# A change to a kernel

A Trainium2 kernel in raw Bass. Each change is traced through the code before it is run; then its result is given, and at the end why.

## The inputs

From the reference program:

~~~python
kernel_name = 'mk_xattn_ffn_d1_seqx_r4_57e658'
~~~

The reference program's inputs, by name, type and shape:

~~~text
x: float32 [4, 512, 256]
ctx_1024: float32 [4, 1601, 256]
L0_xattn_Wq: float32 [256, 256]
L0_xattn_bq: float32 [256]
L0_xattn_Wk: float32 [256, 256]
L0_xattn_bk: float32 [256]
L0_xattn_Wv: float32 [256, 256]
L0_xattn_bv: float32 [256]
L0_xattn_Wo: float32 [256, 256]
L0_xattn_bo: float32 [256]
L0_ffn_gate_w: float32 [8, 256]
L0_ffn_w_up: float32 [8, 768, 256]
L0_ffn_w_down: float32 [8, 256, 384]
L0_ffn_sg_gate: float32 [384, 256]
L0_ffn_sg_up: float32 [384, 256]
L0_ffn_sg_down: float32 [256, 384]
~~~

## The kernel

This version passes the check below. Parts that the changes do not touch are left out, as marked.

~~~python
from contextlib import ExitStack
import concourse.bass as bass
from concourse import mybir
P = 128
F32 = mybir.dt.float32
F32R = mybir.dt.float32r
BF16 = mybir.dt.bfloat16
I32 = mybir.dt.int32
ALU = mybir.AluOpType
ACT = mybir.ActivationFunctionType
AX = mybir.AxisListType
NUM_HEADS = 16
# ... lines 13 to 15 left out
DMA = 16
def build(nc, x, ctxT, wqT, bq, wkT, bk, wvT, bv, woT, bo, gwT, wupT, wdnT, sgT, suT, sdT, out):
    B, S, D = x.shape
    H = NUM_HEADS
    DK = D // H
# ... lines 21 to 23 left out
    C = D // P
    QT = S // P
    N = B * S
    T = N // P
    E = gwT.shape[1]
    HALF = sgT.shape[1]
    M = HALF // P
    TOP_K = 2
    NT = (TOP_K * N + E * (P - 1)) // P
    NT += 1 - NT % 2
    N_SHARED_1 = B - 1
    Z = NT // (4 * (B - 1) + 1)
    assert NT == Z * (4 * (B - 1) + 1) and M == B - 1
    SCALE = float(DK) ** -0.5
    Q_PART = (0, 0, 1, 1, 0, 2)
    K_PART = (0, 1, 0, 1, 2, 0)
    ROWS = DK * len(Q_PART)
    assert S == 512 and D == 256 and H == 2 * HH and ROWS == 96
    with ExitStack() as ctx:
        def sb(name, shape, dt=F32):
# ... lines 44 to 51 stand in the diff
        xs_all = sb("x_res", [P, T, D])
        wdn = sb("w_down", [P, M, E * D])
        wsg = sb("w_sg", [P, C, HALF])
        wsu = sb("w_su", [P, C, HALF])
        wsd = sb("w_sd", [P, M, D])
        gw = sb("gate_w", [P, C, E])
        ident = sb("ident", [P, P])
        identb = sb("identb", [P, P], BF16)
        maskb = sb("maskb", [P, P], BF16)
        beforeb = sb("beforeb", [P, P], BF16)
        onesb = sb("onesb", [P, P], BF16)
# ... lines 63 to 68 stand in the diff
        st_c = sb("st_c", [P, T])
        mean = sb("mean", [P, T])
        rstd = sb("rstd", [P, T])
        std = sb("std", [P, T])
        credit = sb("credit", [P, 4])
        KB = 256
# ... lines 75 to 81 stand in the diff
        ROUTER = 10 * KB
        with nc.sbuf_tensor("router", [P, ROUTER], F32) as router:
            pass
        wup_hi = sb("wup_hi", [P, C, E * 2 * HALF], F32R)
        with nc.sbuf_tensor("wup", [P, C, E * 2 * HALF], F32) as wup:
            pass
        wup_lo = sb("wup_lo", [P, C, E * 2 * HALF], F32R)
        region, size, used = [attention], [REGION], [0]
        def part(words):
            lo = used[0]
            used[0] += words
            assert used[0] <= size[0], used[0] / KB
            return region[0][:, lo:lo + words]
        def parts_of(tensor, words):
            region[0], size[0], used[0] = tensor, words, 0
        xnT = part(C * N).rearrange("p (c n) -> p c n", c=C)
        cT = part(C * N).rearrange("p (c n) -> p c n", c=C)
        pT_at = [sum(HG * (S - P * j) for j in range(k)) for k in range(QT + 1)]
        pT_all = part(pT_at[QT])
        pT = [pT_all[:, pT_at[k]:pT_at[k + 1]].rearrange("p (h q) -> p h q", h=HG) for k in range(QT)]
        qstack = part(2 * HH * S // 2).bitcast(BF16).rearrange("p (a h n) -> p a h n", a=2, h=HH)
        kstack = part(2 * HH * S // 2).bitcast(BF16).rearrange("p (a h n) -> p a h n", a=2, h=HH)
        val = part(2 * S).rearrange("p (a n) -> p a n", a=2)
        rem = part(2 * S).rearrange("p (a n) -> p a n", a=2)
        parts = part(2 * 3 * S // 2).bitcast(BF16).rearrange("p (a i n) -> p a i n", a=2, i=3)
        mneg = part(QT * HG).rearrange("p (k h) -> p k h", k=QT)
        mrem = part(QT * HG).rearrange("p (k h) -> p k h", k=QT)
        mparts = part(QT * 3 * HG // 2).bitcast(BF16).rearrange("p (k i h) -> p k i h", k=QT, i=3)
        mrows = part(S // 2).bitcast(BF16)
        vaug = part(QT * H * 32).rearrange("p (k h w) -> p k h w", k=QT, h=H)
        oT = part(NG * S).rearrange("p (g n) -> p g n", g=NG)
        attn = part(QT * D).rearrange("p (k d) -> p k d", k=QT)
        attnT = part(C * S).rearrange("p (c n) -> p c n", c=C)
        cV = part(C * S).rearrange("p (c n) -> p c n", c=C)
        wq = part(C * D).rearrange("p (c n) -> p c n", c=C)
        wk = part(C * D).rearrange("p (c n) -> p c n", c=C)
        wv = part(C * D).rearrange("p (c n) -> p c n", c=C)
        wo = part(C * D).rearrange("p (c n) -> p c n", c=C)
        bv_bc = part(D)
        bo_bc = part(D)
# ... lines 122 to 131 stand in the diff
        TE = T * E
        parts_of(moe, C * N)
        e_x = part(2 * D).rearrange("p (a d) -> p a d", a=2)
        e_sg = part(2 * HALF).rearrange("p (a d) -> p a d", a=2)
        e_h = part(2 * HALF).rearrange("p (a d) -> p a d", a=2)
# ... lines 137 to 145 stand in the diff
        lg, io, io8, oh1, oh2, ra, rb, rslot = (te() for _ in range(8))
        selb = part(TE // 2).bitcast(BF16).rearrange("p (t e) -> p t e", e=E)
        m1, m2, i1, i2, dl, ex, sm = (part(T) for _ in range(7))
        k128 = part(E * T).rearrange("p (e k) -> p e k", e=E)
        upto = part(E * E).rearrange("p (a b) -> p a b", a=E)
        tot, tiles_of, ends, base = (part(E) for _ in range(4))
        ee = part(E * E).rearrange("p (a b) -> p a b", a=E)
        tio = part(NT * E).rearrange("p (t e) -> p t e", e=E)
        tcmp = part(NT * E).rearrange("p (t e) -> p t e", e=E)
        tnum = part(NT)
        slotf = part(TOP_K * T).rearrange("p (k t) -> p k t", k=TOP_K)
        ld_x = [sem(f"ld_x{b}") for b in range(B)]
# ... lines 158 to 164 stand in the diff
            ("val_ready", "part1_ready", "rem_ready", "part2_ready", "parts_ready"))
        rows_in = [sem("rows_in0"), sem("rows_in1")]
        max_ready, mpart_step, mparts_ready, max_in = (sem(n) for n in
            ("max_ready", "mpart_step", "mparts_ready", "max_in"))
        bo_added = sem("bo_added")
        pv_full, pv_free = sem("pv_full"), sem("pv_free")
        a_full, a_free, b_full, b_free = sem("a_full"), sem("a_free"), sem("b_full"), sem("b_free")
        p_masked, rc_ready, mask_turn = sem("p_masked"), sem("rc_ready"), sem("mask_turn")
        lt_full, lt_read, lg_read, logits_full, route, d_ready, ex_ready, sel_ready, rank_full, slots_ready = (sem(n) for n in
            ("lt_full", "lt_read", "lg_read", "logits_full", "route", "d_ready", "ex_ready", "sel_ready", "rank_full", "slots_ready"))
# ... lines 175 to 180 stand in the diff
            ("e_xt", "e_xTr", "e_up", "e_sgr", "e_hr", "e_ht", "e_hTr", "e_yf", "e_yr"))
        y_in = [sem(f"y_in{i}") for i in range(NYB)]
        comb1, comb2, stored = sem("comb1"), sem("comb2"), sem("stored")
        def heads_in_pair(k):
            return max(2, min(HG, 1024 // ((k + 1) * P)) & ~1)
        def heads_in_bank(k):
            return 1 if k < 2 else min(HG, 512 // (S - k * P))
        R_JOBS = [(k, h, heads_in_pair(k)) for k in range(QT - 1, -1, -1) for h in range(0, HG, heads_in_pair(k))]
        A_GRP = len(R_JOBS)
        A_PRO = 3 + 2 * A_GRP
        A_PER = NG * A_GRP + 2 + 2 + 1 + 1
        A_ALL = A_PRO + B * A_PER - 2 * A_GRP - 3
        S_JOBS = [(k, h, heads_in_bank(k)) for k in range(QT) for h in range(0, HG, heads_in_bank(k))]
        S_N = len(S_JOBS)
        B_SLOT = S_N + 1
        SLOT = [("R", 0), ("PV", 0), ("R", 1), ("PV", 1), ("R", 2),
                ("S", 0), ("R", 3), ("S", 1), ("R", 4), ("S", 2), ("S", 3), ("R", 5), ("S", 4), ("S", 5),
                ("S", 6), ("S", 7), ("PV", 2), ("PV", 3), ("S", 8), ("MAX", 0), ("S", 9), ("S", 10)]
        LOGITS_IN = [A[:, 0, :], A[:, 1, :], pv_bank, A[:, 0, :]]
        assert A_ALL % 2 == 0
        MAX_AT = 9
        assert [n for kind, n in SLOT if kind == "R"] == list(range(A_GRP))
        assert [n for kind, n in SLOT if kind == "S"] == list(range(S_N))
# ... lines 204 to 224 left out
        def _(sp):
            x_t = x.rearrange("b (k p) d -> b p k d", p=P)
            def load_x(b):
                sp.dma_start(xs_all[:, b * QT:(b + 1) * QT, :], x_t[b]).then_inc(ld_x[b], DMA)
            def load_ctx(b, done):
                sp.dma_start(cT[:, :, b * S:(b + 1) * S],
                             ctxT[b].rearrange("(c p) n -> p c n", p=P)[:, :, 0:S]).then_inc(done, DMA)
            load_x(0)
            sp.dma_start(wk, wkT.rearrange("(c p) n -> p c n", p=P)).then_inc(ld_k, DMA)
            load_ctx(0, ld_k)
            sp.dma_start(wq, wqT.rearrange("(c p) n -> p c n", p=P)).then_inc(ld_q, DMA)
            sp.dma_start(bqc, bq).then_inc(ld_q, DMA)
            sp.dma_start(bkc, bk).then_inc(ld_q, DMA)
            load_x(1)
            sp.dma_start(wv, wvT.rearrange("(c p) n -> p c n", p=P)).then_inc(ld_v, DMA)
            sp.dma_start(bv_bc, bv.partition_broadcast(P)).then_inc(ld_v, DMA)
            for b in range(2, B):
                load_x(b)
            for b in range(1, B):
                load_ctx(b, ld_ctx)
            sp.dma_start(wo, woT.rearrange("(c p) n -> p c n", p=P)).then_inc(ld_o, DMA)
            sp.dma_start(bo_bc, bo.partition_broadcast(P)).then_inc(ld_o, DMA)
            def stack(half, u):
                for a, (dst, order) in enumerate(((qstack, Q_PART), (kstack, K_PART))):
                    sp.wait_ge(parts_ready, 2 * u + a + 1)
                    for j, part_of in enumerate(order):
                        sp.dma_start(dst[DK * j:DK * (j + 1), half, :, :],
                                     parts[:, a, part_of, :]).then_inc(rows_in[half], DMA)
            def max_rows(g, n):
                sp.wait_ge(b_free, n + 1)
                h = g % 2 * HG
                sp.dma_start(qstack[ROWS:ROWS + 3, g // 2, h:h + HG, :], mrows[0:3 * HG, :]).then_inc(max_in, DMA)
            stack(0, 0)
# ... lines 258 to 264 stand in the diff
                n_b = B_ATT + b * B_PER
                if not final:
                    sp.wait_ge(a_full, A_PRO + b * A_PER - 1)
                    sp.dma_start(cV, ctxT[bass.ds(b + 1, 1)].rearrange("o (c p) n -> p (o c) n", p=P)[:, :, 0:S]
                                 ).then_inc(ld_cv, DMA)
                max_rows(2, n_b + MAX_AT)
                if not final:
                    zero_rows(4 * b + 1)
                    sp.wait_ge(b_full, n_b + B_SLOT)
                    stack(0, 2 * b + 2)
                max_rows(3, n_b + B_SLOT + MAX_AT)
                if final:
                    for w, w_dram in ((wsg, sgT), (wsu, suT), (wsd, sdT), (gw, gwT)):
                        sp.dma_start(w[:], w_dram.rearrange("(c p) n -> p c n", p=P)).then_inc(ld_moe, DMA)
                else:
                    zero_rows(4 * b + 2)
                    zero_rows(4 * b + 3)
                    max_rows(0, n_b + 2 * B_SLOT + MAX_AT)
                    zero_rows(4 * b + 4)
                    sp.wait_ge(b_full, n_b + 3 * B_SLOT)
                    stack(1, 2 * b + 3)
# ... lines 286 to 292 stand in the diff
                batch(b, False)
            batch(B - 1, True)
            sp.wait_ge(a_free, A_ALL)
# ... lines 296 to 322 stand in the diff
            g = nc.gpsimd
            g.memset(ident[:], 0.0).then_inc(pads, 1)
            pool.wait_ge(pads, 1)
            g.affine_select(out=ident[:], in_=ident[:], compare_op=ALU.not_equal, fill=1.0, base=0,
                            pattern=[[-1, P]], channel_multiplier=1).then_inc(consts, 1)
            g.memset(identb[:], 0.0).then_inc(pads, 1)
            g.memset(maskb[:], 0.0).then_inc(pads, 1)
            g.memset(beforeb[:], 0.0).then_inc(pads, 1)
            g.memset(onesb[:], 1.0).then_inc(pads, 1)
            pool.wait_ge(pads, 5)
            g.affine_select(out=identb[:], in_=identb[:], compare_op=ALU.not_equal, fill=1.0, base=0,
                            pattern=[[-1, P]], channel_multiplier=1).then_inc(consts, 1)
            g.affine_select(out=maskb[:], in_=maskb[:], compare_op=ALU.is_ge, fill=MASKED, base=0,
                            pattern=[[-1, P]], channel_multiplier=1).then_inc(consts, 1)
            g.affine_select(out=beforeb[:], in_=beforeb[:], compare_op=ALU.is_ge, fill=1.0, base=0,
                            pattern=[[-1, P]], channel_multiplier=1).then_inc(consts, 1)
            pool.wait_ge(consts, 4)
            g.memset(kstack[ROWS:P], 1.0).then_inc(fills, 1)
# ... lines 341 to 350 stand in the diff
                            bo_bc.rearrange("p (o d) -> p o d", o=1).to_broadcast([P, T, D]),
                            ALU.add).then_inc(bo_added, 1)
            def pool_turn(signal, count):
                pool.wait_ge(signal, count)
                pool.sem_inc(mask_turn)
            def remainders(u):
                for a in range(2):
                    pool_turn(part1_ready, 2 * u + a + 1)
                    g.tensor_tensor(rem[:, a, :], val[:, a, :], parts[:, a, 0, :], ALU.subtract).then_inc(rem_ready, 1)
            def part3(u):
                for a in range(2):
                    pool_turn(part2_ready, 2 * u + a + 1)
                    g.tensor_tensor(parts[:, a, 2, :], rem[:, a, :], parts[:, a, 1, :],
                                    ALU.subtract).then_inc(parts_ready, 1)
            def mask_group(n, last=False, split=None):
                if split is not None:
                    remainders(split)
                for k in range(QT):
                    if k == 2 and split is not None:
                        part3(split)
                    jobs = sum(job[0] <= k for job in S_JOBS)
                    pool_turn(b_free, n + jobs + (1 if jobs > MAX_AT and not last else 0))
                    diag = pT[k][:, :, 0:P]
                    g.affine_select(out=diag, in_=diag, compare_op=ALU.is_ge, fill=0.0, base=0,
                                    pattern=[[0, HG], [1, P]], channel_multiplier=-1).then_inc(p_masked, 1)
            mask_group(B_GRP0)
            with pool.Fori(0, B - 1) as b:
                for s in range(NG):
                    mask_group(B_ATT + b * B_PER + s * B_SLOT, split={0: 2 * b + 2, 2: 2 * b + 3}.get(s))
            for s in range(NG - 1):
                mask_group(B_ATT + (B - 1) * B_PER + s * B_SLOT, last=s == NG - 2)
            pool.wait_ge(a_free, A_ALL)
            g.iota(io, [[0, T], [1, E]], base=0, channel_multiplier=0,
                   allow_small_or_imprecise_dtypes=True).then_inc(rconsts, 1)
            g.iota(io8, [[0, T], [1, E]], base=E, channel_multiplier=0,
                   allow_small_or_imprecise_dtypes=True).then_inc(rconsts, 1)
            g.iota(k128, [[0, E], [P, T]], base=0, channel_multiplier=0,
                   allow_small_or_imprecise_dtypes=True).then_inc(rconsts, 1)
            g.iota(tio, [[1, NT], [0, E]], base=0, channel_multiplier=0,
                   allow_small_or_imprecise_dtypes=True).then_inc(rconsts, 1)
            g.memset(upto, 1.0).then_inc(rconsts, 1)
# ... lines 392 to 412 stand in the diff
            def ln_transposes(b):
                pe.wait_ge(xs_ready, b + 1)
                for c in range(C):
                    for j in range(QT):
                        last = tr(Bk[:, 2 * LN_PAIR[b] + c, j * P:(j + 1) * P],
                                  xs[b % 2][:, j, c * P:(c + 1) * P], ident[:])
                last.then_inc(b_full, 1)
            def rowmax_scores(g, j, n, par):
                pe.wait_ge(a_free, n - 1)
                k, h0, heads = R_JOBS[j]
                w = (k + 1) * P
                in_bank = heads // 2 if k else HG
                for i in range(heads):
                    h = g % 2 * HG + h0 + i
                    dst = pair(A, par)[:, i // in_bank, i % in_bank * w:(i % in_bank + 1) * w]
                    mm(dst, qstack[0:ROWS, g // 2, h, k * P:w], kstack[0:ROWS, g // 2, h, 0:w],
                       start=True, stop=False)
                    last = mm(dst[:, k * P:w], identb[:], maskb[:], start=False, stop=True)
                last.then_inc(a_full, 1)
# ... lines 432 to 439 left out
            def scoresT(g, j, n, par):
                pe.wait_ge(b_free, n - 2)
                k, h0, heads = S_JOBS[j]
                w = S - k * P
                for i in range(heads):
                    h = g % 2 * HG + h0 + i
                    last = mm(bank(par)[:, i * w:(i + 1) * w], kstack[0:ROWS + 3, g // 2, h, k * P:(k + 1) * P],
                              qstack[0:ROWS + 3, g // 2, h, k * P:S], start=True, stop=True)
                last.then_inc(b_full, 1)
            def probs_v(g, count, k):
# ... lines 450 to 452 left out
                for h in range(HG):
                    last = mm(pv_bank[32 * h:32 * h + 32, k * P:S], vaug[:, k, HG * g + h, :],
# ... lines 455 to 457 left out
            def project_v(n, par, b, src=cV, tiles=range(QT)):
                if tiles[0] == 0:
                    pe.wait_ge(a_free, n - 1)
                    if src is cV:
                        pe.wait_ge(ld_cv, DMA * b)
                for k in tiles:
                    for c in range(C):
                        last = mm(pair(A, par)[:, k // 2, (k % 2) * D:(k % 2 + 1) * D],
# ... lines 466 to 468 left out
            def project(par, a, half, b):
                w, src = ((wq, xnT), (wk, cT))[a]
                for c in range(C):
                    last = mm(pair(A, par)[:, a, :], w[:, c, half * P:(half + 1) * P],
                              src[:, c, bass.ds(b * S, S)], start=c == 0, stop=c == C - 1)
# ... lines 474 to 477 left out
            pe.wait_ge(consts, 1)
# ... lines 479 to 485 left out
            pe.wait_ge(consts, 4)
            pe.wait_ge(fills, 3)
# ... lines 488 to 498 left out
            def slot(g, count, n_b, par_b, rows=None, projection=None, wait_rows=None,
# ... lines 500 to 506 left out
                for kind, j in SLOT:
                    if kind == "R" and rows:
                        rowmax_scores((g + 1) % NG, j, rows[0] + at + j, rows[1] + at + j)
                    elif kind == "PV" and pv:
                        probs_v((g - 1) % NG, count - 1, j)
                    elif kind == "S":
# ... lines 513 to 516 left out
                    elif kind == "MAX" and rows:
# ... lines 518 to 521 left out
            def ln2_transposes(b):
                pe.wait_ge(xs_ready, B + b + 1)
                for c in range(C):
                    n = B_LN2[b] + c
                    pe.wait_ge(b_free, n - 2)
                    for j in range(QT):
                        last = tr(bank(n)[:, j * P:(j + 1) * P], xn2[:, b * QT + j, c * P:(c + 1) * P], ident[:])
                    last.then_inc(b_full, 1)
            def logits(b):
# ... lines 531 to 535 left out
                for c in range(C):
                    last = mm(LOGITS_IN[b][0:E, :], gw[:, c, :], xn2T[:, c, b * S:(b + 1) * S],
# ... lines 538 to 545 left out
            def batch(b, final):
# ... lines 547 to 555 left out
                for g in range(1, NG):
# ... lines 557 to 561 left out
                    if rows is not None:
                        jobs = A_GRP + (projection is not None)
# ... lines 564 to 604 left out
                for k in range(QT):
                    for c in range(C):
                        last = mm(pair(A, par_a)[:, k // 2, (k % 2) * D:(k % 2 + 1) * D],
# ... lines 608 to 611 left out
            with pe.Fori(0, B - 1) as b:
# ... lines 613 to 615 left out
            def shared_up(b, lo=0, hi=M):
                for m in range(lo, hi):
                    for w, dst in zip((wsg, wsu), gu[m]):
                        for c in range(C):
                            last = mm(dst, w[:, c, m * P:(m + 1) * P], xn2T[:, c, bass.ds(b * S, S)],
                                      start=c == 0, stop=c == C - 1)
                    last.then_inc(s_up, 1)
            def shared_down(b):
                pe.wait_ge(s_yfree, b + 1)
                for m in range(M):
                    pe.wait_ge(s_h, b * M + m + 1)
                    for j in range(QT):
                        last = mm(Bk[:, 2 + j // 2, (j % 2) * D:(j % 2 + 1) * D], sg[:, m, j * P:(j + 1) * P],
# ... lines 629 to 644 left out
            for s in range(1, T):
                mm(rank[:, s:T, :], onesb[:], selb[:, 0:T - s, :], start=False, stop=s == T - 1,
                   skip_group_check=True)
            for t in range(T):
                last = mm(Bk[:, 3, 0:E], onesb[:], selb[:, t, :], start=t == 0, stop=t == T - 1)
            last.then_inc(rank_full, 1)
            shared_up(0, 1)
            pe.wait_ge(slots_ready, TOP_K)
# ... lines 653 to 656 left out
            def rows_t(a):
                for c in range(C):
                    last = tr(Bk[:, 0, c * P:(c + 1) * P], e_x[:, a, c * P:(c + 1) * P], ident[:])
                last.then_inc(e_xt, 1)
            def expert(t):
                return pe.value_load(expert_of[0:1, bass.ds(t, 1)], min_val=0, max_val=E - 1)
            def up(t, a, e):
                pe.wait_ge(e_xTr, t + 1)
                for i in range(2):
                    for c in range(C):
                        cols = bass.ds(e * (2 * HALF) + i * HALF, HALF)
# ... lines 668 to 677 left out
            def down(t, a, e, load=None):
                pe.wait_ge(e_hTr, t + 1)
                pe.wait_ge(e_yr, t + 1)
                for m in range(M):
                    last = mm(Bk[:, 2, 0:D], e_hT[:, a, m, :], wdn[:, m, bass.ds(e * D, D)],
                              start=m == 0, stop=m == M - 1)
                    if m == 1 and load is not None:
                        e_next = expert(load)
                last.then_inc(e_yf, 1)
                return e_next if load is not None else None
            pe.wait_ge(up_lo, SPLITS)
            pe.wait_ge(kept, 1)
            pe.wait_ge(e_in[0], DMA)
            rows_t(0)
            pe.wait_ge(e_in[1], DMA)
# ... lines 693 to 698 left out
            pe.wait_ge(e_in[0], 2 * DMA)
            rows_t(0)
            up(2, 0, expert(2))
            with pe.Fori(0, (NT - 3) // 2) as i:
                t = 2 * i + 1
                for a in (1, 0):
# ... lines 705 to 707 left out
                    pe.wait_ge(e_in[a], DMA * (i + (2 if a else 3)))
# ... lines 709 to 712 left out
            e_last = [expert(t) for t in range(NT - 3, NT)]
            pe.wait_ge(e_hTr, NT - 2)
            hidden_t(NT - 2, 1)
            down(NT - 3, 0, e_last[0])
            pe.wait_ge(e_hTr, NT - 1)
            hidden_t(NT - 1, 0)
            down(NT - 2, 1, e_last[1])
            down(NT - 1, 0, e_last[2])
            pe.wait_ge(e_hTr, NT)
            pe.wait_ge(e_yr, NT + 1)
# ... lines 723 to 726 left out
        def _(act):
# ... lines 728 to 732 left out
            def part1(u, n, w):
                if w is not None:
# ... lines 735 to 742 left out
            def ln_copy(b):
                act.wait_ge(b_full, LN_JOB[b] + 1)
                copy(xnT[:, :, b * S:(b + 1) * S], pair(Bk, LN_PAIR[b])).then_inc(b_free, 1)
# ... lines 746 to 748 left out
            deviations(1, QT, T)
# ... lines 750 to 754 left out
            def exps(n, par, pv=None, rows=True, split=None):
                for j, (k, h, heads) in enumerate(S_JOBS):
# ... lines 757 to 762 left out
                    nc.scalar.activation(pT[k][:, h:h + heads, :], bank(par)[:, 0:heads * (S - k * P)],
                                         ACT.Exp).then_inc(b_free, 1)
                    n, par = n + 1, par + 1
                    if split is not None and (k, h + heads) == (1, HG):
                        part2(split)
                return n, par
            def ln2_copies(b):
                for c in range(C):
                    n = B_LN2[b] + c
                    act.wait_ge(b_full, n + 1)
                    copy(xn2T[:, c, b * S:(b + 1) * S], bank(n)).then_inc(b_free, 1)
# ... lines 774 to 776 left out
            def batch(b, final):
# ... lines 778 to 787 left out
                if final:
                    deviations(2, 0, T - QT)
# ... lines 790 to 805 left out
            with act.Fori(0, B - 1) as b:
# ... lines 807 to 814 left out
            deviations(3, T - QT, T)
# ... lines 816 to 848 left out
            with act.Fori(0, (NT - 3) // 2) as i:
# ... lines 850 to 856 left out
            hidden_t(NT - 2, 1)
            hidden_t(NT - 1, 0)
# ... lines 859 to 861 left out
        def _(dve):
            v = nc.vector
            def moments(i, lo, hi, seen):
# ... lines 865 to 867 left out
                v.tensor_tensor(mean_, me, mo, ALU.add).then_inc(ln_step, 1)
                v.tensor_tensor(c, qe, qo, ALU.add).then_inc(ln_step, 1)
                v.tensor_tensor(a, me, mo, ALU.subtract).then_inc(ln_step, 1)
                dve.wait_ge(ln_step, 5 * i + 3)
                v.scalar_tensor_tensor(out=a, in0=a, scalar=0.25, in1=a, op0=ALU.mult,
                                       op1=ALU.mult).then_inc(ln_step, 1)
                v.tensor_scalar(mean_, mean_, 0.5, None, ALU.mult).then_inc(mean_done, 1)
                v.tensor_scalar(c, c, 1.0 / D, EPS, ALU.mult, ALU.add).then_inc(mean_done, 1)
                dve.wait_ge(ln_step, 5 * i + 4)
                dve.wait_ge(mean_done, 3 * i + 2)
                v.tensor_tensor(a, a, c, ALU.add).then_inc(ln_step, 1)
# ... lines 879 to 881 left out
            def normalised(b, dst):
                for j in range(QT):
                    t = b * QT + j
                    last = v.tensor_scalar(dst(j), xs_all[:, bass.ds(t, 1), :], mean[:, bass.ds(t, 1)],
                                           rstd[:, bass.ds(t, 1)], ALU.subtract, ALU.mult)
# ... lines 887 to 891 left out
            def values(n, half, par):
                dve.wait_ge(a_full, n + 1)
                for a, (bias, scale) in enumerate(((bqc, SCALE), (bkc, 1.0))):
                    last = v.tensor_scalar(val[:, a, :], pair(A, par)[:, a, :], bias[:, half:half + 1], scale,
                                           ALU.add, ALU.mult)
# ... lines 897 to 914 left out
            def add_v(n, par):
                dve.wait_ge(a_full, n + 1)
                vv = pair(A, par).rearrange("p a (k h i) -> p (a k) h i", k=2, h=H)
                bb = bv_bc.rearrange("p (o h i) -> p o h i", o=1, h=H).to_broadcast([P, QT, H, DK])
                v.tensor_tensor(vaug[:, :, :, 0:DK], vv, bb, ALU.add).then_inc(a_free, 1)
            dve.wait_ge(fills, 3)
# ... lines 921 to 924 left out
            moments(1, QT, T, T)
# ... lines 926 to 960 left out
            def batch(b, final):
# ... lines 962 to 973 left out
                if final:
                    moments(2, 0, T - QT, 2 * T - QT)
                    normalised(0, ln2_row(0)).then_inc(xs_ready, 1)
                    normalised(1, ln2_row(1)).then_inc(xs_ready, 1)
                for i in range(2):
                    dve.wait_ge(a_full, n + 1)
                    o = pair(A, par).rearrange("p k (h w) -> p k h w", w=32)
                    rci = rc[:, 2 * i:2 * i + 2, :]
                    v.reciprocal(rci, o[:, :, :, DK]).then_inc(rc_ready, 1)
                    dve.wait_ge(rc_ready, 2 * b + i + 1)
                    v.tensor_tensor(attn[:, 2 * i:2 * i + 2, :].rearrange("p k (h i) -> p k h i", h=H),
                                    o[:, :, :, 0:DK],
                                    rci.rearrange("p k (h o) -> p k h o", o=1).to_broadcast([P, 2, H, DK]),
                                    ALU.mult).then_inc(a_free, 1)
                    n, par = n + 1, par + 1
                if not final:
                    add_v(n, par)
                    n, par = n + 1, par + 1
                if final:
                    normalised(2, ln2_row(2)).then_inc(xs_ready, 1)
                dve.wait_ge(a_full, n + 1)
                rows = xs_all[:, bass.ds(b * QT, QT), :]
                v.tensor_tensor(rows, pair(A, par).rearrange("p a (k d) -> p (a k) d", k=2), rows,
                                ALU.add).then_inc(a_free, 1)
                dve.wait_ge(a_free, n + 1)
                for j in range(QT):
# ... lines 1000 to 1006 stand in the diff
            batch(B - 1, True)
            moments(3, T - QT, T, 2 * T)
            normalised(3, ln2_row(3)).then_inc(xs_ready, 1)
            steps = [0]
            def link(ins):
                steps[0] += 1
                ins.then_inc(route, 1)
                dve.wait_ge(route, steps[0])
            def over_e(col):
                return col.rearrange("p (t o) -> p t o", o=1).to_broadcast([P, T, E])
            dve.wait_ge(logits_full, 1)
            dve.wait_ge(rconsts, 6)
            v.tensor_copy(lg, A[:, 2, 0:TE].rearrange("p (t e) -> p t e", e=E)).then_inc(lg_read, 1)
            dve.wait_ge(lg_read, 1)
            def shared_h(b, m):
                dve.wait_ge(s_sg, b * M + m + 1)
                up_ = (A[:, 1, :], A[:, 3, :], Bk[:, 1, :])[m]
                v.tensor_tensor(sg[:, m, :], up_, sg[:, m, :], ALU.mult).then_inc(s_h, 1)
            def shared_y(b):
                dve.wait_ge(s_y, b + 1)
                rows = xs_all[:, bass.ds(b * QT, QT), :]
                v.tensor_tensor(rows, Bk[:, 2:4, :].rearrange("p a (k d) -> p (a k) d", k=2), rows,
                                ALU.add).then_inc(s_yfree, 1)
            link(v.tensor_reduce(m1, lg, AX.X, ALU.max))
            link(v.tensor_tensor(ra, lg, over_e(m1), ALU.is_equal))
            link(v.scalar_tensor_tensor(out=ra, in0=ra, scalar=-float(E), in1=io8, op0=ALU.mult, op1=ALU.add))
            link(v.tensor_reduce(i1, ra, AX.X, ALU.min))
            link(v.tensor_tensor(oh1, io, over_e(i1), ALU.is_equal))
            link(v.scalar_tensor_tensor(out=rb, in0=oh1, scalar=LOWEST, in1=lg, op0=ALU.mult, op1=ALU.add))
            link(v.tensor_reduce(m2, rb, AX.X, ALU.max))
            link(v.tensor_tensor(ra, rb, over_e(m2), ALU.is_equal))
            link(v.scalar_tensor_tensor(out=ra, in0=ra, scalar=-float(E), in1=io8, op0=ALU.mult, op1=ALU.add))
# ... lines 1039 to 1044 stand in the diff
            link(v.tensor_tensor(k128, tot.rearrange("p (e o) -> p e o", o=1).to_broadcast([P, E, T]), k128,
                                 ALU.is_gt))
            link(v.tensor_reduce(tiles_of, k128, AX.X, ALU.add))
            link(v.tensor_tensor(ee, tiles_of.rearrange("p (o e) -> p o e", o=1).to_broadcast([P, E, E]), upto,
                                 ALU.mult))
            link(v.tensor_reduce(ends, ee, AX.X, ALU.add))
            link(v.tensor_tensor(base, ends, tiles_of, ALU.subtract))
            link(v.scalar_tensor_tensor(
                out=rslot, in0=base.rearrange("p (o e) -> p o e", o=1).to_broadcast([P, T, E]), scalar=float(P),
                in1=Bk[:, 2, 0:TE].rearrange("p (t e) -> p t e", e=E), op0=ALU.mult, op1=ALU.add))
# ... lines 1055 to 1061 stand in the diff
                v.tensor_copy(slots[:, k, :], slotf[:, k, :]).then_inc(slots_ready, 1)
            dve.wait_ge(ex_ready, 1)
            link(v.tensor_scalar(sm, ex, 1.0, None, ALU.add))
            link(v.reciprocal(wts[:, 0, :], sm))
            v.tensor_tensor(wts[:, 1, :], ex, wts[:, 0, :], ALU.mult).then_inc(wts_ready, 1)
            for b in range(N_SHARED_1):
                for m in range(M):
                    shared_h(b, m)
                shared_y(b)
                for i in SPLIT_AT[b]:
                    dve.wait_ge(up_hi, i + 1)
                    v.tensor_tensor(piece(wup_lo, i), piece(wup, i), piece(wup_hi, i),
                                    ALU.subtract).then_inc(up_lo, 1)
            def rows_lo(t, a):
                dve.wait_ge(e_xhi, t + 1)
                v.tensor_tensor(e_xT_lo[:, a], Bk[:, 0, 0:C * P].rearrange("p (c n) -> p c n", c=C),
                                e_xT_hi[:, a], ALU.subtract).then_inc(e_xTr, 1)
# ... lines 1079 to 1087 stand in the diff
            hidden(0, 0)
# ... lines 1089 to 1112 stand in the diff
                for m in range(M):
                    shared_h(b, m)
                    combine(t)
                    combine(t + 1)
                    t += 2
                shared_y(b)
            dve.wait_ge(s_yfree, B + 1)
            for t in range(t, T):
                combine(t)
def kernel(x, ctx_1024, L0_xattn_Wq, L0_xattn_bq, L0_xattn_Wk, L0_xattn_bk, L0_xattn_Wv, L0_xattn_bv,
           L0_xattn_Wo, L0_xattn_bo, L0_ffn_gate_w, L0_ffn_w_up, L0_ffn_w_down, L0_ffn_sg_gate,
           L0_ffn_sg_up, L0_ffn_sg_down):
    import numpy as np
    import concourse.bacc as bacc
    from concourse.bass_utils import run_bass_kernel_spmd
    def by_half(a):
        return np.transpose(np.reshape(a, (-1, 2, NUM_HEADS // 2, a.shape[-1] // NUM_HEADS)),
                            (0, 1, 3, 2)).reshape(-1, a.shape[-1])
    arrays = {
# ... lines 1132 to 1146 left out
    aps = {k: nc.dram_tensor(f"in_{k}", a.shape, mybir.dt.from_np(a.dtype), kind="ExternalInput").ap()
           for k, a in arrays.items()}
    out = nc.dram_tensor("out", x.shape, mybir.dt.from_np(np.dtype(x.dtype)), kind="ExternalOutput").ap()
# ... lines 1150 to 1152 left out
~~~

## The check

Each version is built for the chip and then run in the instruction-level simulator with its race detector on. The run must end, and the outputs must be finite and agree with the reference within bounds. A version can fail by a data race, a semaphore race, a deadlock, NaN or inf, wrong values, a read of memory that it has not written, or a refusal by the build. The simulator fills memory that was never written with NaN and refuses most reads of bytes that still belong to an earlier tile.

## Change 1, to the kernel above

~~~diff
--- before.py
+++ after.py
@@ -44,8 +44,9 @@
             return ctx.enter_context(nc.sbuf_tensor(name, shape, dt))
         def sem(name):
             return ctx.enter_context(nc.semaphore(name))
-        xg = nc.dram_tensor("x_by_slot", (NT * P, D), F32, kind="Internal").ap()
-        yg = nc.dram_tensor("y_by_slot", (NT * P, D), F32, kind="Internal").ap()
+        XW = D + 2
+        xg = nc.dram_tensor("x_by_slot", (NT * P, XW), F32, kind="Internal").ap()
+        yc = nc.dram_tensor("y_by_choice", (3 * N + P, D), F32, kind="Internal").ap()
         A = ctx.enter_context(nc.psum_tensor("set_a", [P, 4, 512], F32))
         Bk = ctx.enter_context(nc.psum_tensor("set_b", [P, 4, 512], F32))
         pv_bank = Bk[:, 3, :]
@@ -63,6 +64,10 @@
         slots = sb("slots", [P, TOP_K, T], I32)
         wts = sb("wts", [P, TOP_K, T])
         expert_of = sb("expert_of", [P, NT], I32)
+        expert_f = sb("expert_f", [P, NT])
+        e_who = sb("e_who", [P, 2, 2])
+        e_second = sb("e_second", [P, 2])
+        e_dst = sb("e_dst", [P, 2], I32)
         stats = sb("stats", [P, T, 6])
         st_a = sb("st_a", [P, T])
         st_b = sb("st_b", [P, T])
@@ -75,7 +80,7 @@
         REGION = 140 * KB
         with nc.sbuf_tensor("attention", [P, REGION], F32) as attention:
             pass
-        MOE = 38 * KB
+        MOE = 39 * KB
         moe = sb("moe", [P, MOE])
         e_xT_hi = sb("e_xT_hi", [P, 2, C, P], F32R)
         e_xT_lo = sb("e_xT_lo", [P, 2, C, P], F32R)
@@ -122,10 +127,10 @@
         rc = part(QT * H).rearrange("p (k h) -> p k h", k=QT)
         bqc = part(2)
         bkc = part(2)
-        zeros = part(D)
+        zeros = part(XW)
         xs = [attn, attnT.rearrange("p c (k d) -> p (c k) d", d=D)]
         parts_of(moe, MOE)
-        xn2 = part(T * D).rearrange("p (t d) -> p t d", t=T)
+        xn2 = part(T * XW).rearrange("p (t d) -> p t d", t=T)
         xn2T = part(C * N).rearrange("p (c n) -> p c n", c=C)
         sg = part(M * S).rearrange("p (m n) -> p m n", m=M)
         lgT = [sg[0:E, b % M, :] for b in range(B)]
@@ -137,9 +142,8 @@
         e_hT = part(2 * M * P).rearrange("p (a c n) -> p a c n", a=2, c=M)
         e_y = part(2 * D).rearrange("p (a d) -> p a d", a=2)
         NYB = 4
-        yb = xn2T[:, 0, 0:3 * S].rearrange("p (k n) -> p k n", k=3 * S // D)
-        yb = [[yb[:, 2 * a + k, :] for k in range(TOP_K)] for a in range(3)]
-        yb += [[xn2T[:, 1, k * D:(k + 1) * D] for k in range(TOP_K)]]
+        yb = [xn2T[:, 0, a * S:(a + 1) * S].rearrange("p (k d) -> p k d", k=TOP_K) for a in range(3)]
+        yb += [xn2T[:, 1, 0:S].rearrange("p (k d) -> p k d", k=TOP_K)]
         parts_of(router, ROUTER)
         def te():
             return part(TE).rearrange("p (t e) -> p t e", e=E)
@@ -158,7 +162,7 @@
         ld_k, ld_q, ld_ctx, ld_v, ld_o, ld_cv, ld_moe, ld_up = (sem(n) for n in
             ("ld_k", "ld_q", "ld_ctx", "ld_v", "ld_o", "ld_cv", "ld_moe", "ld_up"))
         zero_ready, xg_zeroed = sem("zero_ready"), sem("xg_zeroed")
-        consts, pads, fills = sem("consts"), sem("pads"), sem("fills")
+        consts, pads, fills, pad_rows = sem("consts"), sem("pads"), sem("fills"), sem("pad_rows")
         st_done, ln_step, std_ready, xs_ready = sem("st_done"), sem("ln_step"), sem("std_ready"), sem("xs_ready")
         mean_done, kept, xnT_ready = sem("mean_done"), sem("kept"), sem("xnT_ready")
         val_ready, part1_ready, rem_ready, part2_ready, parts_ready = (sem(n) for n in
@@ -175,6 +179,8 @@
         rconsts, scattered = sem("rconsts"), sem("scattered")
         s_up, s_sg, s_h, s_y, s_yfree = (sem(n) for n in ("s_up", "s_sg", "s_h", "s_y", "s_yfree"))
         e_in = [sem("e_in0"), sem("e_in1")]
+        who_in = [sem("who_in0"), sem("who_in1")]
+        second, dst_ready = sem("second"), sem("dst_ready")
         e_out = [sem("e_out0"), sem("e_out1")]
         up_hi, up_lo, wts_ready, e_xhi = (sem(n) for n in ("up_hi", "up_lo", "wts_ready", "e_xhi"))
         e_xt, e_xTr, e_up, e_sgr, e_hr, e_ht, e_hTr, e_yf, e_yr = (sem(n) for n in
@@ -258,7 +264,7 @@
             stack(1, 1)
             def zero_rows(piece):
                 sp.dma_start(xg[bass.ds(piece * Z * P, Z * P), :].rearrange("(t p) d -> p t d", p=P),
-                             zeros.rearrange("p (o d) -> p o d", o=1).to_broadcast([P, Z, D])
+                             zeros.rearrange("p (o d) -> p o d", o=1).to_broadcast([P, Z, XW])
                              ).then_inc(xg_zeroed, DMA)
             max_rows(0, MAX_0)
             def batch(b, final):
@@ -286,7 +292,7 @@
                     max_rows(1, n_b + 3 * B_SLOT + MAX_AT)
                     sp.dma_start(wdn[:, bass.ds(b, 1), :], wdnT[bass.ds(b * P, P)].rearrange("p (o n) -> p o n", o=1)
                                  ).then_inc(ld_moe, DMA)
-            sp.wait_ge(fills, 2)
+            sp.wait_ge(pad_rows, 1)
             zero_rows(0)
             max_rows(1, B_GRP0 + MAX_AT)
             with sp.Fori(0, B - 1) as b:
@@ -296,27 +302,37 @@
             for c in range(C):
                 sp.dma_start(wup[:, c, :], wupT[c * P:(c + 1) * P]).then_inc(ld_up, DMA)
             xg_t = xg.rearrange("(t p) d -> t p d", p=P)
-            yg_t = yg.rearrange("(t p) d -> t p d", p=P)
             sp.wait_ge(scattered, DMA * TOP_K * T)
             for a in range(2):
-                sp.dma_start(e_x[:, a, :], xg_t[a]).then_inc(e_in[a], DMA)
+                sp.dma_start(e_x[:, a, :], xg_t[a][:, 0:D]).then_inc(e_in[a], DMA)
+            for a in range(2):
+                sp.dma_start(e_who[:, a, :], xg_t[a][:, D:XW]).then_inc(who_in[a], DMA)
             for t in range(2, 5):
                 sp.wait_ge(e_xt, t - 1)
-                sp.dma_start(e_x[:, t % 2, :], xg_t[t]).then_inc(e_in[t % 2], DMA)
+                sp.dma_start(e_x[:, t % 2, :], xg_t[t][:, 0:D]).then_inc(e_in[t % 2], DMA)
             with sp.Fori(0, (NT - 5) // 2) as i:
                 for a in (1, 0):
                     t = 2 * i + (1 if a else 2)
                     sp.wait_ge(e_xt, t + 3)
-                    sp.dma_start(e_x[:, a, :], xg[bass.ds((t + 4) * P, P), :]).then_inc(e_in[a], DMA)
-                    sp.wait_ge(e_yr, t + 1)
-                    sp.dma_start(yg[bass.ds((t - 1) * P, P), :], e_y[:, 1 - a, :]).then_inc(e_out[1 - a], DMA)
-            for t in range(NT - 5, NT):
-                sp.wait_ge(e_yr, t + 2)
-                sp.dma_start(yg_t[t], e_y[:, t % 2, :]).then_inc(e_out[t % 2], DMA)
+                    sp.dma_start(e_x[:, a, :], xg[bass.ds((t + 4) * P, P), 0:D]).then_inc(e_in[a], DMA)
+                    sp.wait_ge(dst_ready, t)
+                    sp.dma_start(e_who[:, 1 - a, :], xg[bass.ds((t + 1) * P, P), D:XW]).then_inc(who_in[1 - a], DMA)
+            for t in range(NT - 3, NT):
+                sp.wait_ge(dst_ready, t - 1)
+                sp.dma_start(e_who[:, t % 2, :], xg_t[t][:, D:XW]).then_inc(who_in[t % 2], DMA)
+            def results_in(t):
+                sp.dma_start(yb[t % NYB], yc[0:TOP_K * N].rearrange("(k t p) d -> t p k d", k=TOP_K, p=P)[t]
+                             ).then_inc(y_in[t % NYB], DMA)
+            for a in range(2):
+                sp.wait_ge(e_out[a], DMA * ((NT - a + 1) // 2))
             o_t = out.rearrange("b (k p) d -> (b k) p d", p=P)
+            for t in range(NYB):
+                results_in(t)
             for t in range(T):
                 sp.wait_ge(comb2, t + 1)
                 sp.dma_start(o_t[t], xs_all[:, t, :]).then_inc(stored, DMA)
+                if t + NYB < T:
+                    results_in(t + NYB)
             sp.wait_ge(stored, DMA * T)
         @block.gpsimd
         def _(pool):
@@ -341,10 +357,11 @@
             pool.wait_ge(fills, 1)
             g.memset(zeros, 0.0).then_inc(fills, 1)
             g.memset(vaug, 1.0).then_inc(fills, 1)
+            pool.wait_ge(fills, 2)
+            g.iota(zeros[:, D:D + 1], [[0, 1]], base=2 * N, channel_multiplier=1,
+                   allow_small_or_imprecise_dtypes=True).then_inc(pad_rows, 1)
             g.memset(credit[:, 0:1], 0.0).then_inc(s_yfree, 1)
             g.memset(credit[:, 1:2], 0.0).then_inc(e_yr, 1)
-            g.memset(credit[:, 2:3], 0.0).then_inc(e_out[0], DMA)
-            g.memset(credit[:, 3:4], 0.0).then_inc(e_out[1], DMA)
             pool.wait_ge(ld_o, DMA * 2)
             pool.wait_ge(xs_ready, B)
             g.tensor_tensor(xs_all[:], xs_all[:],
@@ -392,21 +409,24 @@
             pool.wait_ge(rconsts, 5)
             g.affine_select(out=upto, in_=upto, compare_op=ALU.is_ge, fill=0.0, base=0,
                             pattern=[[1, E], [-1, E]], channel_multiplier=0).then_inc(rconsts, 1)
+            g.iota(xn2[:, :, D:D + 1], [[P, T], [0, 1]], base=0, channel_multiplier=1,
+                   allow_small_or_imprecise_dtypes=True).then_inc(rconsts, 1)
+            pool.wait_ge(rconsts, 7)
             pool.wait_ge(xg_zeroed, DMA * (NT // Z))
             pool.wait_ge(slots_ready, TOP_K)
             for t in range(T):
                 for k in range(TOP_K):
                     g.indirect_dma_start(xg, bass.IndirectOffsetOnAxis(slots[:, k, t:t + 1], 0),
                                          xn2[:, t, :], None).then_inc(scattered, DMA)
-            for a in range(2):
-                pool.wait_ge(e_out[a], DMA * ((NT - a + 1) // 2 + 1))
-            for t in range(T):
-                if t >= NYB:
-                    pool.wait_ge(comb2, t - NYB + 1)
-                for k in range(TOP_K):
-                    g.indirect_dma_start(yb[t % NYB][k], None, yg,
-                                         bass.IndirectOffsetOnAxis(slots[:, k, t:t + 1], 0)
-                                         ).then_inc(y_in[t % NYB], DMA)
+            def rows_out(t, a):
+                pool.wait_ge(dst_ready, t + 1)
+                pool_turn(e_yr, t + 2)
+                g.indirect_dma_start(yc, bass.IndirectOffsetOnAxis(e_dst[:, a:a + 1], 0),
+                                     e_y[:, a, :], None).then_inc(e_out[a], DMA)
+            with pool.Fori(0, (NT - 1) // 2) as i:
+                rows_out(2 * i, 0)
+                rows_out(2 * i + 1, 1)
+            rows_out(NT - 1, 0)
         @block.tensor
         def _(pe):
             mm, tr = nc.tensor.matmul, nc.tensor.transpose
@@ -1000,7 +1020,7 @@
                     v.bn_stats(stats[:, bass.ds(b * QT + j, 1), :],
                                xs_all[:, bass.ds(b * QT + j, 1), :]).then_inc(st_done, 1)
             def ln2_row(b):
-                return lambda j: xn2[:, b * QT + j:b * QT + j + 1, :]
+                return lambda j: xn2[:, b * QT + j:b * QT + j + 1, 0:D]
             dve.wait_ge(bo_added, 1)
             with dve.Fori(0, B - 1) as b:
                 batch(b, False)
@@ -1039,6 +1059,7 @@
             link(v.tensor_reduce(i2, ra, AX.X, ALU.min))
             link(v.tensor_tensor(oh2, io, over_e(i2), ALU.is_equal))
             v.tensor_tensor(dl, m2, m1, ALU.subtract).then_inc(d_ready, 1)
+            link(v.tensor_copy(xn2[:, :, D + 1:D + 2], i1.rearrange("p (t o) -> p t o", o=1)))
             v.tensor_tensor(selb, oh1, oh2, ALU.add).then_inc(sel_ready, 1)
             dve.wait_ge(rank_full, 1)
             link(v.tensor_copy(tot, Bk[:, 3, 0:E]))
@@ -1055,7 +1076,8 @@
             link(v.tensor_tensor(tcmp, ends.rearrange("p (o e) -> p o e", o=1).to_broadcast([P, NT, E]), tio,
                                  ALU.is_le))
             link(v.tensor_reduce(tnum, tcmp, AX.X, ALU.add))
-            v.tensor_scalar(expert_of[:], tnum, float(E - 1), None, ALU.min).then_inc(kept, 1)
+            link(v.tensor_scalar(expert_f[:], tnum, float(E - 1), None, ALU.min))
+            v.tensor_copy(expert_of[:], expert_f[:]).then_inc(kept, 1)
             for k, oh in enumerate((oh1, oh2)):
                 link(v.tensor_tensor(oh, oh, rslot, ALU.mult))
                 link(v.tensor_reduce(slotf[:, k, :], oh, AX.X, ALU.add))
@@ -1079,9 +1101,16 @@
             def hidden(t, a):
                 dve.wait_ge(e_sgr, t + 1)
                 v.tensor_tensor(e_h[:, a, :], A[:, 2 * a + 1, 0:HALF], e_sg[:, a, :], ALU.mult).then_inc(e_hr, 1)
-            def result(t, a, i):
+            def result(t, a, i, wait=True):
+                if wait:
+                    dve.wait_ge(e_out[a], DMA * i)
+                dve.wait_ge(who_in[a], DMA * (i + 1))
+                v.tensor_scalar(e_second[:, a:a + 1], e_who[:, a, 1:2], expert_f[:, bass.ds(t, 1)], float(N),
+                                ALU.not_equal, ALU.mult).then_inc(second, 1)
+                dve.wait_ge(second, t + 1)
+                v.tensor_tensor(e_dst[:, a:a + 1], e_second[:, a:a + 1], e_who[:, a, 0:1],
+                                ALU.add).then_inc(dst_ready, 1)
                 dve.wait_ge(e_yf, t + 1)
-                dve.wait_ge(e_out[a], DMA * (i + 1))
                 v.tensor_copy(e_y[:, a, :], Bk[:, 2, 0:D]).then_inc(e_yr, 1)
             rows_lo(0, 0)
             rows_lo(1, 1)
@@ -1089,24 +1118,27 @@
             hidden(1, 1)
             rows_lo(2, 0)
             hidden(2, 0)
-            with dve.Fori(0, (NT - 3) // 2) as i:
+            def pair_of_tiles(i, wait):
                 t = 2 * i + 1
                 rows_lo(t + 2, 1)
-                result(t - 1, 0, i)
+                result(t - 1, 0, i, wait)
                 hidden(t + 2, 1)
                 rows_lo(t + 3, 0)
-                result(t, 1, i)
+                result(t, 1, i, wait)
                 hidden(t + 3, 0)
+            pair_of_tiles(0, False)
+            with dve.Fori(1, (NT - 3) // 2) as i:
+                pair_of_tiles(i, True)
             result(NT - 3, 0, (NT - 3) // 2)
             result(NT - 2, 1, (NT - 3) // 2)
             result(NT - 1, 0, (NT - 1) // 2)
             def combine(t):
-                dve.wait_ge(y_in[t % NYB], DMA * TOP_K * (t // NYB + 1))
+                dve.wait_ge(y_in[t % NYB], DMA * (t // NYB + 1))
                 row = xs_all[:, t, :]
-                v.scalar_tensor_tensor(out=row, in0=yb[t % NYB][0], scalar=wts[:, 0, t:t + 1], in1=row,
+                v.scalar_tensor_tensor(out=row, in0=yb[t % NYB][:, 0, :], scalar=wts[:, 0, t:t + 1], in1=row,
                                        op0=ALU.mult, op1=ALU.add).then_inc(comb1, 1)
                 dve.wait_ge(comb1, t + 1)
-                v.scalar_tensor_tensor(out=row, in0=yb[t % NYB][1], scalar=wts[:, 1, t:t + 1], in1=row,
+                v.scalar_tensor_tensor(out=row, in0=yb[t % NYB][:, 1, :], scalar=wts[:, 1, t:t + 1], in1=row,
                                        op0=ALU.mult, op1=ALU.add).then_inc(comb2, 1)
             t = 0
             for b in range(N_SHARED_1, B):
~~~

### Trace

1. The diff, hunk by hunk.
- `XW = D + 2`; `xg` rows become 258 words; `yg` gives way to `yc`, 3N+P rows.
- New tensors `expert_f`, `e_who`, `e_second`, `e_dst`; MOE goes from 38 to 39 KiB; `zeros` and the `xn2` rows widen; `yb` is reshaped.
- New semaphores `pad_rows`, `who_in`, `second`, `dst_ready`.
- SP: wider zeroing, `e_x` loads of columns 0:D, `e_who` loads, plain loads of `yc`, no result stores.
- Pool: pad iota, token-number iota, result scatters by `e_dst`; two credits and all gathers are removed.
- DVE: first choice copied into `xn2`, `expert_f`, `result` computes destinations, first loop trip peeled, `combine` counts.

2. Sizes. B=4 and M=3 follow from LOGITS_IN and the asserts, so N=2048, T=16, HALF=384. E=8 fits NT: 4096+1016=5112, 5112//128=39, odd. Z=39/13=3. HG=4 gives 11 S_JOBS, matching SLOT.

3. Space. The old moe uses 4096+4096+1536=9728 words, exactly 38 KiB. The new one uses 4128+4096+1536=9760 of 9984. The scratch view uses 512+768+768+768+512=3328 of 4096. moe 39, e_xT 4, wup_hi 48 and wup_lo 48 make 139 KiB, under the 140 KiB attention reservation, which stays the peak. The other listed tensors come to about 52 KiB, plus some 188 bytes. The total of about 192 KiB is clear of 208.

4. Does the shift put a new name on live attention bytes? xnT is 0..4096, cT 4096..8192, pT 8192..13312.
- xn2 row 15 reaches 4128, touching cT batch 0 columns. It is written after the last attention work, and the projections from cT are long done.
- xn2T is 4128..8224; its last 32 words are columns 2016..2047 of c=1, in pT[0]. Only `ln2_copies(3)` writes them, behind PE transposes that follow all PV matmuls. Batches 0..2 end at word 7712.
- sg moves to 8224..9760, still in pT[0], which held it before.
- The router uses 2183 words from 11008, ending at 13191, below qstack at 13312.
These close.

5. Tail. attention reaches `zeros` at 35196 and ends at 35454. wup is now 23296..35584 and covers `zeros`; it formerly ended at 35328 and covered its first 132 words. The wup load comes behind the zeroing DMAs on the same SP queue, far later. The Trainium skill says a completed later descriptor implies earlier ones on that engine's queue finished reading, but not writing. This is read against later write, on the same 128-partition spray, and the relation is not new.

6. Padding rows. Pool waits `fills` 2, then writes column 256 with 4096+p; column 257 stays 0. The vaug memset may also raise `fills`, but it follows the zeros memset on every core. SP waits `pad_rows`, which implies both writes. Thirteen pieces of three tiles fill 39.

7. Token metadata. The iota `[[P, T], [0, 1]]` gives 128t+p in [P,T,1]. Pool waits `rconsts` 7 before scattering. DVE's wait for 6 counts same-engine increments in order. `i1` is linked before the copy, which is linked before `slots_ready`. The scatter therefore sends 258 written words.

8. Destination arithmetic. First choice: i1 equals `expert_f`, row n. Second choice: different expert, row n+2048. All 4096 rows that are later read are written. Pads give 4096+p or 6144+p; the maximum 6271 is inside 6272. Rows within one scatter are unique. `tensor_scalar` takes a [P,1] pointer and an immediate, as `values` does; the int32 output holds exact small integers.

9. `who_in` counts. Tiles 0 and 1 load first. Trip i=0: `dst_ready` 1 then tile 2 into slot 0; `dst_ready` 2 then tile 3 into slot 1. Middle, i=8: t=17 loads tile 18 after 17 destinations; slot 0's tile 16 is the seventeenth. Last, i=16: tiles 34 and 35. Then tiles 36, 37, 38 wait for 35, 36, 37, each covering the slot's previous owner. `result(36,0,18)` needs 19 loads in slot 0: tiles 0..36 even make 19.

10. `e_out` without credits. `result(2i,0,i)` waits 16i, the scatters of even tiles before it, ahead of the writes to `e_dst` and `e_y`. Tile 37 needs 18 odd completions, 1..35; tile 38 needs 19 even ones. SP finally waits 20 and 19 times 16, all 39. Each slot has one scatter in flight, so its increments do not mix. Pool waits `e_yr` t+2, which is one remaining credit plus t+1 results.

11. Could the engines lock? At SP i=0 the first metadata refill waits `e_xt` 4 and `dst_ready` 1. Tile 0 and tile 1 metadata are already loaded, and DVE reaches `result(0)` after `rows_lo(3)`. At i=1 SP loads e_x tile 7 after transpose 6, then waits `dst_ready` 3; tile 2 metadata came in trip 0. `e_x` tile 5 was issued before any dependence on `result(2)`. At the end tile 38's `e_x` is issued at i=16. No cycle appears. The unprinted PE loop lines are not changed.

12. Result loads. `yc[0:2N]` rearranged gives [P,2,256], matching `yb`. Four buffers are loaded after all `e_out`; the refill of t+4 waits `comb2` t+1. `y_in` counts one DMA per use: t=15 waits 64, its fourth load. `yb` uses xn2T columns of batches 0..2 in c=0 and batch 0 in c=1, not the last batch's 1536..2047.

13. Are scatter destinations ordered across tiles? Tiles two apart are, through `e_out`. Adjacent tiles are not: empty tail tiles, clamped to expert 7, both write 6144+p. Nothing waits between them; the skill warns that same-queue DMAs are not ordered by completion. These rows are never read, so values cannot change. Both are issued on the same Pool queue. Whether the detector reports such data-dependent overlap on one queue is not settled by the printed lines. This stays a possible B.

14. Weighing. Counts, indices, aliases and operands all close. The riskiest new access is the unordered write of discard rows by neighbouring scatters; it is harmless in value, and the single Pool queue is its only order. For rows that are read, the SP waits on both `e_out` semaphores close it. The forecast is a pass, with a data race as the main alternative.

Verdict before the run: it passes the check (chance of passing: 77 in 100).

### Result

The version failed with a data race.

~~~text
RaceCondition: Single-core race (core 0)
WRITE(y_by_choice) without proper synchronization with prior op WRITE(y_by_choice) that updates e_out0 to 304, but this WRITE only waited on e_out0 >= 288. Both are SDMA packets (numbered per (queue, engine) ring, over the whole run, in the order their producers registered them): prior is packet #68 on SWDGE queue 0 (qPoolDynamic) engine 0; current is packet #69 on SWDGE queue 0 (qPoolDynamic) engine 0: same ring (engine 0), but no packet from #68 up to (not including) #69 carries DMB or WB, and a bit on the later packet itself orders nothing before it. Remedy: DMB or WB on the earlier packet  [cut]
Prior Instruction I-722 :  PL DMACopy out=[dt.float32@y_by_choice_set:[[256, 6272], [1, 256]]] in=[dt.float32@moe_set+2816:[[9984, 128], [1, 256]], dt.int32@e_dst_set:[[2, 128], [1, 1]], R[Pool_last_index_720]] queue=qPoolDynamic mode=Copy oob_is_err=True cce_op=AluOpType.bypass single_packet=False ant_dge_precooked=False  update:S[e_out0]+=16
Current Instruction I-730 :  PL DMACopy out=[dt.float32@y_by_choice_set:[[256, 6272], [1, 256]]] in=[dt.float32@moe_set+3072:[[9984, 128], [1, 256]], dt.int32@e_dst_set+1:[[2, 128], [1, 1]], R[Pool_last_index_728]] queue=qPoolDynamic mode=Copy oob_is_err=True cce_op=AluOpType.bypass single_packet=False ant_dge_precooked=False  update:S[e_out1]+=16
~~~

## Trying a fix

Step 13 found it. I-722 is tile 36's scatter, raising `e_out0` to 304; I-730 is tile 37's, ordered only behind 288, tile 34's. Both name discard rows of `y_by_choice`. Pool must wait for each scatter's full count before issuing the next. The message is cut after its remedy.

~~~diff
--- before.py
+++ after.py
@@ -419,13 +419,14 @@
                     g.indirect_dma_start(xg, bass.IndirectOffsetOnAxis(slots[:, k, t:t + 1], 0),
                                          xn2[:, t, :], None).then_inc(scattered, DMA)
-            def rows_out(t, a):
+            def rows_out(t, a, n):
                 pool.wait_ge(dst_ready, t + 1)
                 pool_turn(e_yr, t + 2)
                 g.indirect_dma_start(yc, bass.IndirectOffsetOnAxis(e_dst[:, a:a + 1], 0),
                                      e_y[:, a, :], None).then_inc(e_out[a], DMA)
+                pool.wait_ge(e_out[a], DMA * n)
             with pool.Fori(0, (NT - 1) // 2) as i:
-                rows_out(2 * i, 0)
-                rows_out(2 * i + 1, 1)
-            rows_out(NT - 1, 0)
+                rows_out(2 * i, 0, i + 1)
+                rows_out(2 * i + 1, 1, i + 1)
+            rows_out(NT - 1, 0, (NT + 1) // 2)
         @block.tensor
         def _(pe):
~~~

Tile 36 now waits for 304 on `e_out0` before tile 37 is issued, and every other neighbouring pair closes likewise. The counts are i+1 in each slot and 20 for tile 38, none of them zero. Each wait depends only on a DMA already issued, so no cycle arises, and no space changes. The remaining risk is a fault in the later `yc` loads or `combine`, which the first stop may have hidden. Chance of passing: 86 in 100.

The patched version passed the check.

The run confirms the waits across slots and shows no second fault; the patched version was not run on a chip. The patch cures the fault, but gives up all overlap between neighbouring scatters, including pairs with disjoint rows, and the wait after tile 38 repeats SP's. "Pool must wait for each scatter's full count" is too strong: discard rows that differ between neighbouring tiles would also do.

## Why change 1 failed

The Trainium skill's DMA page decides the case: the writes of two DMAs through one engine and queue are not ordered, and a wait for the first one's full completion count before the second is issued is what orders them. Before the change no such order was needed, since tile t's store filled its own rows of `yg`. On a chip the overlap is real but falls on rows of `yc` beyond `TOP_K * N`, which are unread, so values should survive (not run).

The trace in hindsight. Step 13 found the place and the rows, then left the case open: "Whether the detector reports such data-dependent overlap on one queue is not settled". Step 14 went wrong by treating "the single Pool queue" as an order. The skill rule cited in step 13 already denies that, and the check fails a data race without exempting unread rows. Step 10's counts were right, but it compared tiles two apart; laying `result(36,0,18)` beside tile 36's own completion shows the gap before tile 37. The 4096 choices need at least 32 of the 39 tiles, so up to seven empty tail tiles are possible. The patched version leaves the sizes and the `who_in` counts of steps 3 and 9 as they were, and they hold.

To carry over. When ordered result stores become indirect scatters over alternating slots, list the rows that padding and empty tiles write, and require a completion wait across slots wherever two tiles can share one. An unread destination and a shared queue do not satisfy this check.
